# A change to a kernel

A Trainium2 kernel in raw Bass. Each change is traced through the code before it is run; then its result is given, and at the end why.

## The inputs

From the reference program:

~~~python
kernel_name = 'mk_cond_seq_d1_seqx_r2_a3c5b6'
~~~

The reference program's inputs, by name, type and shape:

~~~text
x: float32 [2, 2048, 576]
cond_1152: float32 [2, 576]
L0_cond_w_mod: float32 [576, 3456]
L0_cond_b_mod: float32 [3456]
L0_cond_w_qkv: float32 [576, 1728]
L0_cond_b_qkv: float32 [1728]
L0_cond_g_q: float32 [36]
L0_cond_g_k: float32 [36]
L0_cond_w_proj: float32 [576, 576]
L0_cond_b_proj: float32 [576]
L0_cond_w1: float32 [576, 2304]
L0_cond_b1: float32 [2304]
L0_cond_w2: float32 [2304, 576]
L0_cond_b2: float32 [576]
~~~

## The kernel

This version passes the check below. Parts that the changes do not touch are left out, as marked.

~~~python
import concourse.bass as bass
import numpy as np
from concourse import mybir
# ... lines 4 to 12 stand in the diff
AX = mybir.AxisListType
B, N, H = 2, 2048, 576
NH = 16
HD = H // NH
MLP = 4 * H
EPS = 1e-6
P = 128
KF = H // P
KT = H - KF * P
KC = KF + 1
CH = 512
TPC = CH // P
NCH = N // CH
NT = N // P
GH = 4
# ... lines 28 to 37 stand in the diff
HALF = H // 2
WS = 64.0
STEPS = NT // 2
UNITS = GH * NCH
LAG = 3
# ... lines 43 to 49 stand in the diff
    shape[axis] = n
    return v.broadcast_to(shape)
class Start:
    AHEAD = 2
    SLICED = KC + 1
    COLS = 3 * GW
    def __init__(self, nc, ctx, keep, place, ps, wq, xhi, x, c, w_mod, b_mod, w_qkv, b_qkv, g_q, g_k, b2, gates_dram):
        sb = lambda n, s, d, at: place("st_" + n, s, d, at)
        sem = lambda n: ctx.enter_context(nc.semaphore("st_" + n))
        self.nc, self.keep, self.ps, self.wq = nc, keep, ps, wq
        self.c, self.w_mod, self.b_mod, self.w_qkv, self.b_qkv = c, w_mod, b_mod, w_qkv, b_qkv
        self.g_q, self.g_k, self.b2, self.gates_dram = g_q, g_k, b2, gates_dram
# ... lines 62 to 79 stand in the diff
        self.lone_mean = sb("lone_mean", [P, 8], F32, 211072)
        self.c_loaded, self.small_loaded, self.b2_loaded = sem("c_loaded"), sem("small_loaded"), sem("b2_loaded")
        self.zeroed, self.exp_ready, self.silu_step, self.silu_ready = sem("zeroed"), sem("silu_exp"), sem("silu_step"), sem("silu_ready")
        self.gain_step, self.ident_zero, self.ident_done = sem("gain_step"), sem("ident_zero"), sem("ident_done")
# ... lines 84 to 88 left out
        self.blank, self.mean_ready, self.centred, self.high, self.low = sem("blank"), sem("mean"), sem("centred"), sem("high"), sem("low")
        self.ones_ready, self.stk_ready = sem("ones"), sem("stk_ready")
# ... lines 91 to 122 left out
        rows = self.gates_dram.rearrange("(b v n) -> b v n", b=B, v=3)
        for v, q, part in ((0, 0, 0), (1, 96, 0), (2, 96, 1)):
# ... lines 125 to 134 left out
        for p0, k, src in ((0, KF, tail), (KT, KF, tail), (0, KC, tail), (KT, KC, bias)):
# ... lines 136 to 139 left out
        part = lambda i, p0, p1: self.word[n][i][p0:p1, :].rearrange("p (t n) -> p t n", t=3)
        for k in range(KF):
            sp.dma_start(part(k, 0, P), self.of_group(self.w_qkv[k * P:(k + 1) * P, :], g)).then_inc(self.w_loaded, 16)
        for p0, i, src in ((0, KF, tail), (KT, KF, tail), (0, KC, tail), (KT, KC, bias)):
# ... lines 144 to 147 left out
        nc, sT, cT, eT, rT = self.nc, self.sT, self.cT, self.eT, self.rT
# ... lines 149 to 159 left out
        nc, keep, gain2, bound = self.nc, self.keep, self.gain2, self.bound
# ... lines 161 to 172 left out
        tiles = ([self.wm_first[:, k, :] for k in range(KC)],
                 [self.wm_low[:, k, :] for k in range(3)] + [self.wm_mid[:, :], self.wm_tail[:, :]])[s]
# ... lines 175 to 186 left out
        n, rows = 32 * (2, 4)[s], self.rows[s]
# ... lines 188 to 202 left out
        for v, add in ((0, 0.0), (1, 1.0)):
# ... lines 204 to 215 left out
        nc, mean = self.nc, self.mean[g]
# ... lines 217 to 238 left out
        st, cols, wq = self.stage[g], self.group_cols(g), self.wq
# ... lines 240 to 242 left out
        st, cols, wq = self.stage[g], self.group_cols(g), self.wq
# ... lines 244 to 246 left out
    def slice_at(self, G, u, late=0):
# ... lines 248 to 262 left out
        cols, word, wq = self.group_cols(self.AHEAD + n), self.word[n][i], self.wq
# ... lines 264 to 275 left out
        cols, word, wq = self.group_cols(self.AHEAD + n), self.word[n][i], self.wq
# ... lines 277 to 284 left out
def split_products(xhi, xlo, w, tokens, cols, bias=True):
    for k in range(KF):
        yield xhi[:, k, tokens], w[:, k, cols]
        yield xhi[:, k, tokens], w[:, KF + k, cols]
        yield xlo[:, k, tokens], w[:, k, cols]
    yield xhi[:, KF, tokens], w[:, 8, cols]
    if bias:
        yield xlo[0:97, KF, tokens], w[0:97, 9, cols]
    else:
        yield xlo[:, KF, tokens], w[:, 8, cols]
def attention_mlp(nc, keep, place, x, c, w_mod, b_mod, w_qkv, b_qkv, g_q, g_k, b2, sums_dram, den_dram, rden_dram, mods_dram, out, halves,
                  w_proj, b_proj, w1, b1, w2, gates_dram):
    with ExitStack() as ctx:
        sem = lambda n: ctx.enter_context(nc.semaphore("at_" + n))
        xf = x.rearrange("b n h -> (b n) h")
        GROUPS = B * NG
# ... lines 301 to 308 left out
        PARTS = ((0, 0, 4, 2, 0), (1, 0, 4, 4, 1), (2, 0, 2, 5, 2), (2, 2, 4, 6, 3), (3, 0, 1, 7, 4), (3, 1, 2, 8, 4), (3, 2, 3, 9, 5), (3, 3, 4, 10, 5))
        RAWS, STORED = 10, (4, 4, 2, 2, 2, 2)
        sb = lambda n, s, d, at: place("at_" + n, s, d, at)
        wq = sb("wq", [P, 10, 3 * H], F16, 0)
# ... lines 313 to 331 stand in the diff
        nmv = sb("nmv", [P, NT, 2], F32, 209664)
        nrstd = sb("nrstd", [P, 2, NT], F32, 209792)
        tssq = sb("tssq", [P, 2, QK], F32, 209920)
        diag = sb("diag", [P, P], F16, 209984)
        nmax = sb("nmax", [P, 1], F32, 210240)
        mv = sb("mv", [P, TPC, 2], F32, 210272)
        rstd = sb("rstd", [P, 2, TPC], F32, 210304)
# ... lines 339 to 345 stand in the diff
        acc = ps[:, 4:6, :].rearrange("p a n -> p (a n)")
        row_bank = lambda G: ps[:, 7 if G else 5, :]
        tile_pair = ps[:, 6:8, :].rearrange("p a n -> p (a n)")
        def tile_bank(X, c0, c1):
            return tile_pair[:, bass.ds((X % 2) * CH + c0, c1 - c0)]
        x_loaded = [sem("x_loaded0"), sem("x_loaded1")]
        stats_ready, mv_ready, var_ready, rstd_ready, y_ready = sem("stats"), sem("mv"), sem("var"), sem("rstd"), sem("y")
        xt_ready, aff_ready, xhi_ready, xlo_ready = sem("xt"), sem("aff"), sem("xhi"), sem("xlo")
        qkv_ready, raw_ready = sem("qkv"), sem("raw")
# ... lines 355 to 362 stand in the diff
        n_rows, n_hole, n_scaled, n_hat, n_hi, n_lo, n_turned = (
            sem("n_" + n) for n in ("rows", "hole", "scaled", "hat", "hi", "lo", "turned"))
        w_loaded, w_high, w_low, w_stored = sem("w_loaded"), sem("w_high"), sem("w_low"), sem("w_stored")
        SLICED = NG
        SLICES = Mlp.SLICES
        word = xy[:, 0:H].rearrange("p (a n) -> p a n", a=2)
        word_hi, word_lo = wq[:, 0:2, 0:HALF], wq[:, 2:4, 0:HALF]
# ... lines 370 to 378 stand in the diff
        hat_hi, hat_lo = ([t[:, e, HOLE:N] for t in hole] for e in range(2))
        hat_rows = [[t[:, e:e + 2, at:at + HALF] for t, e, at in zip(hole_later, es, (HOLE // 2, c, HOLE // 2))] for es, c in (((2, 4, 2), 0), ((4, 4, 4), HALF))]
# ... lines 381 to 393 left out
        def _(sp):
# ... lines 395 to 399 left out
            def turn_heads(m):
                t, i0, i1, _, n = PARTS[m]
# ... lines 402 to 426 left out
            for stored, tiles in zip(tq_stored, STORED):
                sp.wait_ge(stored, 16 * tiles)
            def store_sums(G, u):
                U = G * UNITS + u
# ... lines 431 to 439 stand in the diff
                sp.wait_ge(n_mv, r + 1)
                sp.dma_start(xy[:, 0:H], xf[N + r * P:N + r * P + P, :]).then_inc(n_loaded, 16)
# ... lines 442 to 444 left out
            def unit(G, u):
                U = G * UNITS + u
# ... lines 447 to 483 left out
                if 0 <= i < SLICES:
                    src, half, r0, cols = slices[i]
# ... lines 486 to 506 left out
            store_sums(GROUPS - 1, UNITS - 1)
            sp.wait_ge(oT_stored, OS * (GROUPS * UNITS + OT))
# ... lines 509 to 534 stand in the diff
                    pool.tensor_tensor(tssq[:, 1, :], tssq[:, 0, :], keep.head_eps[:, 0:QK], ALU.add).then_inc(t_msq, 1)
                pool.wait_ge(t_msq, X + 1)
                pool.tensor_tensor(tssq[:, 1, :], tssq[:, 1, :], keep.power[:, 0:QK], ALU.pow).then_inc(t_rstd, 1)
# ... lines 538 to 542 left out
            def power(m):
                t, i0, i1 = PARTS[m][0:3]
# ... lines 545 to 564 left out
            for k in range(KC):
                pool.wait_ge(aff_ready, k + 1)
                pool.tensor_copy(xhi[:, k, 0:CH], aff[:, k % 2, :]).then_inc(xhi_ready, 1)
                if k == 1:
# ... lines 569 to 589 stand in the diff
                    pool.wait_ge(n_mv, NT + 1)
                    pool.tensor_tensor(nrstd[:, 0, :], nmv[:, :, 1], keep.eps[:, 0:1].broadcast_to([P, NT]), ALU.add).then_inc(n_var, 1)
                    pool.wait_ge(n_var, 1)
                    pool.tensor_tensor(nrstd[:, 1, :], nrstd[:, 0, :], keep.power[:, 0:NT], ALU.pow).then_inc(n_rstd, 1)
                if (G in HAT_GROUPS and u == 0) or (G == HATS_IN and u == LATE_FROM):
# ... lines 595 to 598 left out
                    pool.tensor_scalar(scale_row[n], scale_row[n], 1.0, None, ALU.add).then_inc(n_hole, 1)
                if U + 1 < TILES:
                    tile_power(U + 1)
                if start.slice_at(G, u):
# ... lines 603 to 610 stand in the diff
            def tile_high(X):
                act.wait_ge(t_yg, X + 1)
                act.wait_ge(t_stored, 16 * X + 16)
                act.copy(tstk[:, :, 1:1 + HD], txc[:, :, :]).then_inc(t_high, 1)
            def tile_high_again():
                act.copy(tstk[:, 0:GH, 1 + 2 * HD:SW], txc[:, 0:GH, :])
# ... lines 617 to 632 stand in the diff
                act.copy(hat_hi[n][:, 0:H], xy[:, 0:H])
                act.copy(hat_hi[n][:, H:KC * P], xy[:, KF * P:H]).then_inc(n_hi, 1)
# ... lines 635 to 638 left out
            def unit(G, u, sliced=False):
                U = G * UNITS + u
                at_end = isinstance(u, int) and u == UNITS - 1
                first = isinstance(u, int) and U == 0
                X = U + 1
                tail, fresh = G < GROUPS - 1, G < GROUPS - 2 or (G == GROUPS - 2 and not at_end)
# ... lines 645 to 652 stand in the diff
                    elif s == 0:
                        act.wait_ge(start.gates_stored, 16 * 3 * B)
                    act.activation(p[:, s % NP, :], ps[:, 2 * (s % 2):2 * (s % 2) + 2, :].rearrange("p a n -> p (a n)"),
                                   ACT.Exp).then_inc(exp_done, 1)
                    if tail and s == 1:
# ... lines 658 to 664 stand in the diff
                    if hat_in(G, u):
# ... lines 666 to 688 left out
            def raw(n):
                t, i0, i1 = (n // 2, 2 * (n % 2), 2 * (n % 2) + 2) if n < RAWS - TPC else (NCH - 1, n - RAWS + TPC, n - RAWS + TPC + 1)
                act.wait_ge(qkv_ready, n + 1)
                if t >= 2 and i0 == 0:
# ... lines 693 to 700 stand in the diff
                if m:
                    act.wait_ge(ssq_ready, m)
                act.activation(sq[:, i0:i1, :], xc[:, t % 2, i0:i1, :, :].rearrange("p i e d -> p i (e d)"), ACT.Square).then_inc(sq_ready, 1)
            def high(m):
                t, i0, i1 = PARTS[m][0:3]
# ... lines 706 to 710 left out
                part, heads = stk[:, t % 2, i0:i1, :, :], xc[:, t % 2, i0:i1, :, :]
# ... lines 712 to 773 left out
            for G in range(GROUPS):
# ... lines 775 to 791 left out
                else:
                    with act.Fori(0, sliced) as u:
                        unit(G, u, True)
# ... lines 795 to 801 stand in the diff
            def tile_sum(X):
                dve.wait_ge(t_sq, X + 1)
                nc.vector.tensor_reduce(tssq[:, 0, :], txc[:, :, :], AX.X, ALU.add).then_inc(t_ssq, 1)
                if isinstance(X, int) and X in EPS_BY_POOL:
# ... lines 806 to 814 left out
            def tile_low(X):
                dve.wait_ge(t_high, 2 * X + 2)
                for e, at in ((0, 1 + HD), (GH, 1 + 2 * HD)):
                    last = nc.vector.tensor_tensor(tstk[:, e:e + GH, at:at + HD], txc[:, e:e + GH, :], tstk[:, e:e + GH, 1:1 + HD], ALU.subtract)
                last.then_inc(t_low, 1)
# ... lines 820 to 825 stand in the diff
                    return 2 * (u - half)
                if isinstance(u, int) and s in (0, 1) and half < G * UNITS + u <= UNITS:
                    return 2 * (G * UNITS + u - half) - 1
# ... lines 829 to 843 left out
            def unit(G, u, sliced=False):
                U = G * UNITS + u
                at_end = isinstance(u, int) and u == UNITS - 1
                first = isinstance(u, int) and U == 0
                X = U + 1
                tail, fresh = G < GROUPS - 1, G < GROUPS - 2 or (G == GROUPS - 2 and not at_end)
# ... lines 850 to 857 stand in the diff
                        tile_low(U)
# ... lines 859 to 1024 left out
            for G in range(GROUPS):
# ... lines 1026 to 1044 left out
                else:
                    with dve.Fori(0, sliced) as u:
                        unit(G, u, True)
# ... lines 1048 to 1053 stand in the diff
            def scores(G, U, h, qc, s):
# ... lines 1055 to 1090 stand in the diff
                    n = t * KC + k
# ... lines 1092 to 1098 left out
            def product(t, i):
# ... lines 1100 to 1103 left out
                t0 = (t * TPC + i) * P
                ops = list(split_products(xhi, xlo, wq, slice(t0, t0 + P), slice(None)))
# ... lines 1106 to 1155 left out
            pe.wait_ge(start.cols_ready, 2)
            tile_products(0, 0, 1, range(0, 14))
# ... lines 1158 to 1192 stand in the diff
                    with pe.Fori(0, GH * NT) as n:
                        g, h, i = G * GH * NT + n, n // NT, n % NT
                        if G == 0:
                            pe.wait_ge(raw_ready, RAWS)
# ... lines 1197 to 1207 left out
                        last.then_inc(g_scores, 1)
                        pe.wait_ge(g_diag, g + 1)
# ... lines 1210 to 1226 stand in the diff
    while f < end:
        h, d = f // HD, f % HD
        heads = (end - f) // HD if d == 0 else 0
        width = heads * HD if heads else min(HD - d, end - f)
# ... lines 1231 to 1237 stand in the diff
    CHUNKS = B * NCH
# ... lines 1239 to 1253 stand in the diff
        sb = lambda n, s, d, at: place("ml_" + n, s, d, at)
        sem = lambda n: ctx.enter_context(nc.semaphore("ml_" + n))
        self.nc, self.keep, self.ps, self.ends = nc, keep, ps, ends
        self.xf = x.rearrange("b n h -> (b n) h")
        self.outf = out.rearrange("b n h -> (b n) h")
        self.sums_dram, self.den_dram, self.rden_dram, self.gates_dram = sums_dram, den_dram, rden_dram, gates_dram
# ... lines 1260 to 1262 left out
        self.ohi = sb("ohi", [P, KC, CH], F16, 52992)
        self.olo = sb("olo", [P, KC, CH], F16, 58112)
        held = sb("held", [P, 2 * 3 * CH], F32, 63232)
        self.tok = held[:, 0:TPC * KC * P].rearrange("p (i n) -> p i n", i=TPC)
        self.slot = held[:, :].rearrange("p (s v n) -> p s v n", s=2, v=3)
        self.xhi = sb("xhi", [P, KC, CH], F16, 75520)
        self.xlo = sb("xlo", [P, KC, CH], F16, 80640)
        self.aff = sb("aff", [P, 2, CH], F32, 85760)
        self.gates = sb("gates", [P, B, 3, H], F32, 89856)
        self.part = sb("part", [P, 2, H], F32, 103680)
# ... lines 1273 to 1279 left out
        self.mv = sb("mv", [P, TPC, 2], F32, 209344)
        self.rstd = sb("rstd", [P, 2, TPC], F32, 209376)
# ... lines 1282 to 1288 stand in the diff
        self.xt_ready, self.aff_ready, self.xhi_ready, self.xlo_ready = (
            sem("xt"), sem("aff"), sem("xhi"), sem("xlo"))
        self.up_ready, self.gelu_done, self.hhi_ready, self.hlo_ready, self.out_ready = (
            sem("up"), sem("gelu"), sem("hhi"), sem("hlo"), sem("outr"))
        self.gates_loaded, self.b1_loaded = sem("gates_loaded"), sem("b1_loaded")
        self.blank, self.wp_loaded, self.w1_loaded, self.w2_loaded = sem("blank"), sem("wp_loaded"), sem("w1_loaded"), sem("w2_loaded")
# ... lines 1295 to 1301 stand in the diff
    def total(self, k):
        return self.slot[:, k % 2, 0, :]
# ... lines 1304 to 1317 left out
    def load_sums(self, sp, J, ks):
        for k in ks:
            rows = P if k < KF else KT
            loaded = self.held_loaded[k % 2]
# ... lines 1322 to 1330 stand in the diff
    def load_x(self, sp, J):
        sp.wait_ge(self.stored, 16 * J if J else 16)
        sp.dma_start(self.x1[:, (J % 2) * TPC:(J % 2 + 1) * TPC, :],
                     self.xf[J * CH:(J + 1) * CH, :].rearrange("(i p) n -> p i n", p=P)).then_inc(self.x_loaded, 16)
    def load_wp(self, sp):
        wp, rows = self.wp, lambda half, r0, r1: self.halves.wp[half, r0:r1, :]
        for half in range(2):
# ... lines 1338 to 1341 left out
        for half, row in ((0, 64), (1, 96)):
            sp.dma_start(wp[row:row + 1, 9, :], rows(half, H, H + 1)).then_inc(self.wp_loaded, 16)
    def load_w1(self, sp):
        w1, rows = self.w1, lambda half, r0, r1: self.halves.w1[half, r0:r1, :]
        for half in range(2):
            sp.dma_start(w1[:, half * KF:(half + 1) * KF, :], rows(half, 0, KF * P).rearrange("(k p) n -> p k n", p=P)).then_inc(self.w1_loaded, 16)
            for odd in range(2):
                side = (half + odd) % 2
# ... lines 1350 to 1352 left out
        for half in range(2):
# ... lines 1354 to 1359 left out
    def sync_early(self, sp, u):
        ends = self.ends
        if u == 0:
            sp.wait_ge(ends.t_mm, self.TILES)
            sp.wait_ge(ends.t_stored, 16 * self.TILES + 16)
            sp.wait_ge(ends.scores_ready, (self.UNITS_DONE - UNITS) * STEPS)
            sp.wait_ge(self.rden_stored, 16)
# ... lines 1367 to 1373 stand in the diff
                sp.dma_start(self.b1col[:, :], self.b1.rearrange("(f p) -> p f", p=P)).then_inc(self.b1_loaded, 16)
# ... lines 1375 to 1389 left out
        for J in range(self.CHUNKS - 1):
# ... lines 1391 to 1399 left out
        last = self.CHUNKS - 1
# ... lines 1401 to 1416 left out
        for J in range(self.CHUNKS):
# ... lines 1418 to 1449 left out
    def scalar(self, act):
        def gelu(J, f):
# ... lines 1452 to 1454 left out
            act.activation(self.g32[:, f % 2, :], self.up_bank(f), ACT.Gelu_apprx_tanh, bias=self.b1col[:, f:f + 1],
                           scale=1.0 / WS).then_inc(self.gelu_done, 1)
        act.wait_ge(self.b1_loaded, 16)
        for J in range(self.CHUNKS):
            more = J + 1 < self.CHUNKS
            for f in range(FT):
                gelu(J, f)
                if more and f in self.HIGH_AT:
                    self.high_o(act, J + 1, self.HIGH_AT[f])
# ... lines 1464 to 1474 stand in the diff
        dve.wait_ge(self.ohi_ready, J * KC + k + 1)
        self.nc.vector.tensor_tensor(self.olo[0:rows, k, :], self.total(k)[0:rows, :], self.ohi[0:rows, k, :], ALU.subtract).then_inc(self.olo_ready, 1)
# ... lines 1477 to 1479 left out
    def vector_early(self, dve, u, s):
        if u == 0 and s == 2:
# ... lines 1482 to 1489 stand in the diff
            self.low_o(dve, 0, self.LOW_IN[u])
# ... lines 1491 to 1496 left out
        if u in self.NORMAL_IN:
# ... lines 1498 to 1508 left out
            if s == 5:
                dve.wait_ge(self.first_rstd, i + 1)
                row = self.x1[:, i, :]
# ... lines 1512 to 1522 left out
        gate = self.gates[:, b, v, :].rearrange("p (h n) -> p h n", h=2)
        self.nc.vector.tensor_tensor(self.part[:, i % 2, :].rearrange("p (h n) -> p h n", h=2), pair, gate, ALU.mult).then_inc(self.pair_taken, 1)
    def add_part(self, dve, J, i, r, after):
        row = self.x1[:, (J % 2) * TPC + i, :]
# ... lines 1527 to 1531 left out
    def vector(self, dve):
        nc, keep = self.nc, self.keep
# ... lines 1534 to 1582 left out
        for J in range(self.CHUNKS):
            more = J + 1 < self.CHUNKS
            for f in range(FT):
                if J == 0 and f == FT - 1:
                    dve.wait_ge(self.rden_stored, 16 * B)
# ... lines 1588 to 1596 stand in the diff
                project(J + 1, TPC + 2 * TPC * J)
            down(J, (2 * TPC if more else TPC) + 2 * TPC * J, more)
# ... lines 1599 to 1606 left out
    def tensor_early(self, pe, u, s):
        if u in self.PROJECT_IN and self.PROJECT_AT[s]:
            i, (n0, n1) = self.PROJECT_IN[u], self.PROJECT_AT[s]
            ops = list(split_products(self.ohi, self.olo, self.wp, slice(i * P, (i + 1) * P), slice(0, H)))
# ... lines 1611 to 1628 left out
    def tensor(self, pe):
        nc, keep, ends = self.nc, self.keep, self.ends
        def by_token(i, r, ops, awaited=None):
# ... lines 1632 to 1700 left out
        for J in range(self.CHUNKS):
            more = J + 1 < self.CHUNKS
# ... lines 1703 to 1706 left out
class Keep:
    def __init__(self, ctx, nc):
        sb = lambda n, s, d: ctx.enter_context(nc.sbuf_tensor(n, s, d))
# ... lines 1710 to 1712 left out
        self.eps = sb("eps", [P, TPC], F32)
        self.head_eps = sb("head_eps", [P, TPC * QK], F32)
        self.gate = sb("gate", [P, 28], F32)
        self.ones16 = sb("ones16", [P, 1], F16)
        self.gain = sb("gain", [P, HD], F32)
# ... lines 1718 to 1724 stand in the diff
    halves = Halves(nc.dram_tensor("w_proj_halves", (2, H + 1, H), F16, kind="Internal").ap(),
                    nc.dram_tensor("w1_halves", (2, H, MLP), F16, kind="Internal").ap(),
                    nc.dram_tensor("w2_halves", (2, MLP, H), F16, kind="Internal").ap())
    with ExitStack() as ctx:
        keep = Keep(ctx, nc)
        def place(name, shape, dtype, at):
            with ExitStack() as one:
                if at:
                    one.enter_context(nc.sbuf_tensor(name + "_below", [P, at // 4], F32))
                return one.enter_context(nc.sbuf_tensor(name, shape, dtype))
# ... lines 1735 to 1738 left out
def kernel(**inputs):
# ... lines 1740 to 1750 left out
    gates_dram = nc.dram_tensor("gates_row", (B * 3 * H,), F32, kind="Internal").ap()
    dit_block(nc, *args, out, o_dram, gates_dram)
    return _run(nc, [arrays], core_ids=[0]).results[0]["out_0"]
~~~

## The check

Each version is built for the chip and then run in the instruction-level simulator with its race detector on. The run must end, and the outputs must be finite and agree with the reference within bounds. A version can fail by a data race, a semaphore race, a deadlock, NaN or inf, wrong values, a read of memory that it has not written, or a refusal by the build. The simulator fills memory that was never written with NaN and refuses most reads of bytes that still belong to an earlier tile.

## Change 1, to the kernel above

~~~diff
--- before.py
+++ after.py
@@ -4,9 +4,7 @@
 from collections import namedtuple
 from contextlib import ExitStack
 F32 = mybir.dt.float32
-F32R = mybir.dt.float32r
 F16 = mybir.dt.float16
-BF16 = mybir.dt.bfloat16
 I32 = mybir.dt.int32
 ALU = mybir.AluOpType
 ACT = mybir.ActivationFunctionType
@@ -28,10 +26,8 @@
 NG = NH // GH
 GW = GH * HD
 QK = 2 * GH
-VW = 2 * HD + 1
-VP = VW + 1
 RW = HD + 1
-RP = RW + 1
+HP = P // 2
 SW = 3 * HD + 1
 SP = 112
 FT = MLP // P
@@ -43,7 +39,7 @@
 NP = 4
 SAFE = 64.0
 OT = 2
-OS = 3 * 16
+OS = 2 * 16
 def bcast(ap, axis, n):
     v = ap.unsqueeze(axis)
     shape = list(v.shape)
@@ -62,18 +58,18 @@
         self.wm_first = sb("wm_first", [P, KC, 2 * H], F32, 75520)
         self.wm_low = sb("wm_low", [P, 3, 4 * H], F32, 75520)
         self.wm_mid = sb("wm_mid", [P, 4 * H], F32, 117504)
-        self.wm_tail = sb("wm_tail", [P, 4 * H], F32, 126720)
+        self.wm_tail = sb("wm_tail", [P, 4 * H], F32, 127232)
         self.rows = (sb("rows_first", [P, KC * P], F32, 103168), sb("rows_rest", [P, KC * P], F32, 207104))
         self.gate_rows = sb("gate_rows", [P, 2, H], F32, 159488)
         self.b2_rows = sb("b2_rows", [P, H], F32, 164096)
-        self.sT = sb("sT", [P, KC, 32], F32, 156928)
-        self.cT, self.eT, self.rT = (sb(n, [P, KC, B], F32, 157568 + 64 * i) for i, n in enumerate(("cT", "eT", "rT")))
-        self.gain2 = sb("gain2", [P, 2, HD], F32, 157760)
-        self.bound = sb("bound", [P, 2], F32, 158080)
-        self.mean = [sb(f"mean{g}", [P, self.SLICED * 8], F32, 158144 + 192 * g) for g in range(self.AHEAD)]
-        self.stage = [sb(f"stage{g}", [P, self.SLICED, self.COLS], F32, (126720, 192256)[g]) for g in range(self.AHEAD)]
+        self.sT = sb("sT", [P, KC, 32], F32, 157440)
+        self.cT, self.eT, self.rT = (sb(n, [P, KC, B], F32, 158080 + 64 * i) for i, n in enumerate(("cT", "eT", "rT")))
+        self.gain2 = sb("gain2", [P, 2, HD], F32, 158272)
+        self.bound = sb("bound", [P, 2], F32, 158592)
+        self.mean = [sb(f"mean{g}", [P, self.SLICED * 8], F32, 158656 + 192 * g) for g in range(self.AHEAD)]
+        self.stage = [sb(f"stage{g}", [P, self.SLICED, self.COLS], F32, (127232, 192256)[g]) for g in range(self.AHEAD)]
         self.tails, self.bias_hi = xhi[:, 0, N - CH:N - CH + self.COLS], xhi[:, 1, N - CH:N - CH + self.COLS]
-        later = self.later = [sb(f"later{g}", [P, QK, N // 2], F32, at) for g, at in ((2, 126720), (3, 75520))]
+        later = self.later = [sb(f"later{g}", [P, QK, N // 2], F32, at) for g, at in ((2, 127232), (3, 75520))]
         self.word = [[t[:, i, N // 4:N // 4 + self.COLS] for i in range(self.SLICED)] for t in later]
         self.word_hi = [t[:, QK - 1, N // 4:N // 4 + self.COLS // 2].bitcast(F16) for t in later]
         self.lone = sb("lone", [P, 8], F32, 211040)
@@ -313,19 +309,17 @@
         xhi = sb("xhi", [P, KC, N], F16, 34560)
         xlo = sb("xlo", [P, KC, N], F16, 55040)
         qk_even = sb("qk_even", [P, QK, N], F16, 75520)
-        v32 = sb("v32", [P, 2 * NT, GH, HD], F32, 108288)
-        qk_odd = sb("qk_odd", [P, QK, N], F16, 126720)
-        stk = sb("stk", [P, 2, TPC, QK, P], F16, 126720)
-        sq = sb("sq", [P, TPC, 2 * GW], F32, 143104)
-        xc = sb("xc", [P, 2, TPC, QK, HD], F32, 147712)
-        p = sb("p", [P, NP, 2 * CH], F32, 159488)
-        plo = sb("plo", [P, NP, 2 * CH], F32R, 175872)
+        v32 = sb("v32", [P, 2 * NT, GH, RW], F32, 108288)
+        qk_odd = sb("qk_odd", [P, QK, N], F16, 127232)
+        stk = sb("stk", [P, 2, TPC, QK, P], F16, 127232)
+        sq = sb("sq", [P, TPC, 2 * GW], F32, 143616)
+        xc = sb("xc", [P, 2, TPC, QK, HD], F32, 148224)
+        p = sb("p", [P, NP, 2 * CH], F32, 160000)
         xin = sb("xin", [P, 2 * TPC, H], F32, 159488)
         y = sb("y", [P, TPC, KC * P], F32, 177920)
         aff = sb("aff", [P, 2, CH], F32, 188160)
-        v16 = sb("v16", [P, 2, NT, VP], F16, 192256)
-        vr = sb("vr", [P, 2, NT, RP], F32R, 196992)
-        oT = sb("oT", [VW, CH], F32, 201856)
+        half = sb("half", [RW, CH], F32, 196992)
+        oT = sb("oT", [RW, CH], F32, 201856)
         tstk = sb("tstk", [P, QK, P], F16, 203904)
         txc = sb("txc", [P, QK, HD], F32, 205952)
         xy = sb("xy", [P, KC * P], F32, 207104)
@@ -339,7 +333,6 @@
         ssq = sb("ssq", [P, 2, 2, TPC * QK], F32, 210336)
         stats = sb("stats", [P, TPC, 2, 6], F32, 210848)
         nstats = stats[:, 0, :, :]
-        pgate = keep.gate[:, 16:20]
         qkT = (qk_even, qk_odd)
         ps = ctx.enter_context(nc.psum_tensor("at_ps", [P, 8, 512], F32))
         mm_bank = lambda i: ps[:, i, :]
@@ -355,8 +348,8 @@
         sq_ready, ssq_ready, msq_ready, hrstd_ready = sem("sq"), sem("ssq"), sem("msq"), sem("hrstd")
         yn_ready, yg_ready, high_ready, low_ready = sem("yn"), sem("yg"), sem("high"), sem("low")
         tq_stored = [sem(f"tq_stored{n}") for n in range(len(STORED))]
-        scores_ready, exp_done, plo_ready, pv_done = sem("scores"), sem("exp"), sem("plo"), sem("pv")
-        oT_ready, oT_stored = sem("oT"), sem("oT_stored")
+        scores_ready, exp_done, pv_done = sem("scores"), sem("exp"), sem("pv")
+        half_ready, oT_ready, oT_stored = sem("half"), sem("oT"), sem("oT_stored")
         t_mm, t_sq, t_ssq, t_msq, t_rstd, t_yn, t_yg, t_high, t_low, t_stored = (
             sem("t_" + n) for n in ("mm", "sq", "ssq", "msq", "rstd", "yn", "yg", "high", "low", "stored"))
         n_loaded, n_stats, n_mv, n_var, n_rstd = (sem("n_" + n) for n in ("loaded", "stats", "mv", "var", "rstd"))
@@ -370,9 +363,8 @@
         slices = ([(w_proj[k * P:min((k + 1) * P, H), :], halves.wp, k * P, slice(0, H)) for k in range(KC)] + [(b_proj.unsqueeze(0), halves.wp, H, slice(0, H))] +
                   [(w1[k * P:min((k + 1) * P, H), c0:c0 + H], halves.w1, k * P, slice(c0, c0 + H)) for c0 in range(0, MLP, H) for k in range(KC)] +
                   [(w2[f * P:(f + 1) * P, :], halves.w2, f * P, slice(0, H)) for f in range(FT)])
-        vh_ready, head_ready, first_head = sem("vh"), sem("head"), sem("first_head")
         g_scores, g_max, g_diag, g_row, g_done = sem("g_scores"), sem("g_max"), sem("g_diag"), sem("g_row"), sem("g_done")
-        ends = Ends(t_mm, t_yn, t_stored, scores_ready, head_ready, pv_done, exp_done, oT_ready, oT_stored)
+        ends = Ends(t_mm, t_yn, t_stored, scores_ready, pv_done, exp_done, oT_ready, oT_stored)
         start = Start(nc, ctx, keep, place, ps, wq, xhi, x, c, w_mod, b_mod, w_qkv, b_qkv, g_q, g_k, b2, gates_dram)
         rest = Mlp(nc, ctx, keep, place, ps, ends, x, sums_dram, den_dram, rden_dram, out, halves, b1, gates_dram)
         hole, hole_later = [qkT[(HATS_IN + 1) % 2], qkT[HATS_IN % 2], qkT[HATS_IN % 2]], [start.later[HATS_IN % 2], start.later[1 - HATS_IN % 2], start.later[1 - HATS_IN % 2]]
@@ -431,9 +423,8 @@
                 C, h = (G // NG) * NCH + u % NCH, (G % NG) * GH + u // NCH
                 sp.wait_ge(oT_ready, U + 1 + OT)
                 sp.wait_ge(oT_stored, OS * (U + OT))
-                for part, p0 in ((0, 0), (1, RW)):
-                    sp.dma_start(sums_dram[part, bass.ds(C, 1), bass.ds(h * HD, HD), :].rearrange("c d t -> (c d) t"),
-                                 oT[p0:p0 + HD, :]).then_inc(oT_stored, 16)
+                sp.dma_start(sums_dram[bass.ds(C, 1), bass.ds(h * HD, HD), :].rearrange("c d t -> (c d) t"),
+                             oT[0:HD, :]).then_inc(oT_stored, 16)
                 sp.dma_start(den_dram[bass.ds(C, 1), bass.ds(h, 1), :].rearrange("c h t -> (c h) t"),
                              oT[HD:RW, :]).then_inc(oT_stored, 16)
             def load_row(r):
@@ -509,26 +500,6 @@
             rest.sync(sp)
         @block.gpsimd
         def _(pool):
-            gate = lambda n: pool.tensor_tensor(pgate[:, n:n + 1], keep.eps[:, 0:1], keep.eps[:, 0:1], ALU.add)
-            def head(Hh):
-                part, h = (Hh // GH) % 2, Hh % GH
-                v = v32[:, part * NT:(part + 1) * NT, h, :]
-                pool.wait_ge(pv_done, max(Hh - 1, 0) * NCH * STEPS + 1)
-                gate(0)
-                pool.tensor_copy(vr[:, Hh % 2, :, 0:HD], v)
-                pool.tensor_copy(v16[:, Hh % 2, :, 0:HD], v).then_inc(vh_ready, 1)
-                pool.wait_ge(vh_ready, Hh)
-                gate(1)
-                pool.tensor_tensor(v16[:, Hh % 2, :, RW:VW], v, v16[:, Hh % 2, :, 0:HD], ALU.subtract).then_inc(head_ready, 1)
-            def head_of(n, t0, t1):
-                v, tiles = v32[:, t0:t1, 0, :], slice(t0, t1)
-                pool.wait_ge(raw_ready, RAWS if t1 == NT else 2 * t1 // TPC)
-                gate(2)
-                pool.tensor_copy(vr[:, 0, tiles, 0:HD], v)
-                pool.tensor_copy(v16[:, 0, tiles, 0:HD], v).then_inc(first_head, 1)
-                pool.wait_ge(first_head, 2 * n + 1)
-                gate(1)
-                pool.tensor_tensor(v16[:, 0, tiles, RW:VW], v, v16[:, 0, tiles, 0:HD], ALU.subtract).then_inc(first_head, 1)
             def tile_power(X):
                 if X in EPS_BY_POOL:
                     pool.wait_ge(t_ssq, X + 1)
@@ -569,21 +540,17 @@
                     rstd_of(1)
             rstd_of(2)
             power(0)
-            pool.wait_ge(start.low, 2)
-            pool.memset(v16[:, :, :, HD:HD + 1], 1.0)
-            pool.memset(vr[:, :, :, HD:HD + 1].bitcast(F32), 1.0).then_inc(start.ones_ready, 1)
             rstd_of(3)
             pool.wait_ge(start.rows_ready, 2)
             for a in range(2):
                 pool.memset(stk[:, a, :, 0:GH, 0:1], 0.0)
                 pool.memset(stk[:, a, :, GH:QK, 0:1], 1.0)
                 pool.memset(stk[:, a, :, :, SW:P], 0.0).then_inc(start.stk_ready, 1)
+            pool.memset(v32[:, :, :, HD:RW], 1.0).then_inc(start.ones_ready, 1)
             power(1)
-            head_of(0, 0, NT // 2)
             for m in range(2, len(PARTS)):
                 power(m)
             tile_power(0)
-            head_of(1, NT // 2, NT)
             for U in range(GROUPS * UNITS):
                 G, u = U // UNITS, U % UNITS
                 if U == RSTD_IN * UNITS:
@@ -603,8 +570,6 @@
                     start.centre_word(pool, *start.slice_at(G, u))
                 if G == GROUPS - 1:
                     rest.gpsimd_early(pool, u)
-                if u % NCH == 2 and U // NCH + 1 < B * NH:
-                    head(U // NCH + 1)
             rest.gpsimd(pool)
         @block.scalar
         def _(act):
@@ -617,16 +582,12 @@
                 act.copy(tstk[:, GH:QK, 1 + HD:1 + 2 * HD], txc[:, GH:QK, :]).then_inc(t_high, 1)
             def tile_v(X, row):
                 act.wait_ge(t_mm, X + 1)
-                act.activation(v32[:, bass.ds(row, 1), :, :].rearrange("p a h d -> p (a h d)"), tile_bank(X, 2 * GW, 3 * GW),
+                act.activation(v32[:, bass.ds(row, 1), :, 0:HD].rearrange("p a h d -> p (a h) d"), tile_bank(X, 2 * GW, 3 * GW).rearrange("p (h d) -> p h d", d=HD),
                                ACT.Copy, scale=1.0 / WS)
             def tile_square(X):
                 act.wait_ge(t_low, X + 1)
                 act.wait_ge(t_high, 2 * X + 1)
                 act.activation(txc[:, :, :].rearrange("p e d -> p (e d)"), tile_bank(X, 0, 2 * GW), ACT.Square).then_inc(t_sq, 1)
-            def keep_oT(U):
-                act.wait_ge(pv_done, U * STEPS + 1)
-                act.wait_ge(oT_stored, (U + 1) * OS)
-                act.copy(oT[:, :], acc[0:VW, bass.ds(((U + 1) % 2) * CH, CH)]).then_inc(oT_ready, 1)
             def hat_high(n, r):
                 act.wait_ge(n_hat, r + 1)
                 act.wait_ge(n_turned, 32 * r + 32)
@@ -645,8 +606,6 @@
                 row = (G % 2) * NT if at_end else ((G + 1) % 2) * NT + u + 1
                 for s in range(STEPS):
                     n = U * STEPS + s
-                    if s == LAG and not first:
-                        keep_oT(U)
                     act.wait_ge(scores_ready, n + 1)
                     if not first or s >= NP:
                         act.wait_ge(pv_done, n + 1 - NP + 1)
@@ -658,7 +617,7 @@
                         tile_high(U)
                     if tail and s == 2:
                         tile_high_again()
-                    if fresh and s == 2:
+                    if fresh and s == (4 if at_end else 2):
                         tile_v(X, row)
                     if fresh and s == 4:
                         tile_square(X)
@@ -693,8 +652,8 @@
                     act.wait_ge(low_ready, t - 1)
                     act.wait_ge(high_ready, 2 * t - 2)
                 act.copy(xc[:, t % 2, i0:i1, :, :].rearrange("p i e d -> p i (e d)"), ps[:, i0:i1, 0:2 * GW])
-                act.activation(v32[:, t * TPC + i0:t * TPC + i1, :, :].rearrange("p i h d -> p i (h d)"),
-                               ps[:, i0:i1, 2 * GW:3 * GW], ACT.Copy, scale=1.0 / WS).then_inc(raw_ready, 1)
+                act.activation(v32[:, t * TPC + i0:t * TPC + i1, :, 0:HD],
+                               ps[:, i0:i1, 2 * GW:3 * GW].rearrange("p i (h d) -> p i h d", d=HD), ACT.Copy, scale=1.0 / WS).then_inc(raw_ready, 1)
             def square(m):
                 t, i0, i1, raws, _ = PARTS[m]
                 act.wait_ge(raw_ready, raws)
@@ -795,7 +754,6 @@
                     with act.Fori(sliced, UNITS - 1) as u:
                         unit(G, u)
                 unit(G, UNITS - 1, sliced == UNITS)
-            keep_oT(GROUPS * UNITS)
             rest.scalar(act)
         @block.vector
         def _(dve):
@@ -820,6 +778,13 @@
             def word_lower(i):
                 dve.wait_ge(w_high, i + 1)
                 nc.vector.scalar_tensor_tensor(out=word_lo, in0=word, scalar=WS, in1=word_hi, op0=ALU.mult, op1=ALU.subtract).then_inc(w_low, 1)
+            def keep_sums(U):
+                bank = bass.ds(((U + 1) % 2) * CH, CH)
+                dve.wait_ge(pv_done, U * STEPS + 1)
+                nc.vector.tensor_copy(half[:, :], acc[HP:HP + RW, bank]).then_inc(half_ready, 1)
+                dve.wait_ge(half_ready, U)
+                dve.wait_ge(oT_stored, (U + 1) * OS)
+                nc.vector.tensor_tensor(oT[:, :], acc[0:RW, bank], half[:, :], ALU.add).then_inc(oT_ready, 1)
             def stats_row(G, u, s):
                 half = UNITS // 2
                 if G == STATS_IN and isinstance(u, int) and u >= half and s in (4, 5):
@@ -850,8 +815,8 @@
                 for s in range(STEPS):
                     n = U * STEPS + s
                     dve.wait_ge(exp_done, n + 3)
-                    high = p[:, s % NP, :].bitcast(BF16).rearrange("p (n t) -> p n t", t=2)[:, :, 1]
-                    nc.vector.tensor_tensor(plo[:, s % NP, :], p[:, s % NP, :], high, ALU.subtract).then_inc(plo_ready, 1)
+                    if s == LAG and not first:
+                        keep_sums(U)
                     if tail and s == 0:
                         tile_normal(U)
                     if tail and s == 2:
@@ -1048,6 +1013,7 @@
                     for u in range(sliced, UNITS - 1):
                         unit(G, u)
                 unit(G, UNITS - 1, sliced == UNITS)
+            keep_sums(GROUPS * UNITS)
             rest.vector(dve)
         @block.tensor
         def _(pe):
@@ -1055,36 +1021,34 @@
                 pe.wait_ge(exp_done, U * STEPS + s + 1)
                 qk = qkT[G % 2]
                 for a in range(2):
-                    last = nc.tensor.matmul(ps[:, 2 * (s % 2) + a, :], qk[0:SW, GH + h, (2 * s + a) * P:(2 * s + a + 1) * P],
-                                            qk[0:SW, h, bass.ds(qc * CH, CH)], start=True, stop=True)
+                    for c in range(0, P, HP):
+                        key = (2 * s + a) * P + c
+                        last = nc.tensor.matmul(ps[c:c + HP, 2 * (s % 2) + a, :], qk[0:SW, GH + h, key:key + HP],
+                                                qk[0:SW, h, qc * CH:(qc + 1) * CH], start=True, stop=True)
                 last.then_inc(scores_ready, 1)
-            def sums(U, h, s):
-                pe.wait_ge(plo_ready, U * STEPS + s + 1)
+            def sums(G, U, h, s):
+                pe.wait_ge(exp_done, U * STEPS + s + 3)
+                bank = slice((U % 2) * CH, (U % 2 + 1) * CH)
                 for a in range(2):
-                    high = p[:, s % NP, a * CH:(a + 1) * CH].bitcast(BF16).rearrange("p (n t) -> p n t", t=2)[:, :, 1]
-                    nc.tensor.matmul(acc[0:VW, bass.ds((U % 2) * CH, CH)],
-                                     v16[:, h % 2, 2 * s + a, 0:VW], high,
-                                     start=(s == 0 and a == 0), stop=False, skip_group_check=True)
-                    last = nc.tensor.matmul(acc[0:RW, bass.ds((U % 2) * CH, CH)],
-                                            vr[:, h % 2, 2 * s + a, 0:RW],
-                                            plo[:, s % NP, a * CH:(a + 1) * CH],
-                                            start=False, stop=(s == STEPS - 1 and a == 1), skip_group_check=True)
+                    last = nc.tensor.matmul(acc[a * HP:a * HP + RW, bank], v32[:, (G % 2) * NT + 2 * s + a, h, :], p[:, s % NP, a * CH:(a + 1) * CH],
+                                            start=(s == 0), stop=(s == STEPS - 1))
                 last.then_inc(pv_done, 1)
             def tile_products(X, t, G, some):
-                ops = list(split_products(xhi, xlo, wq, bass.ds(t * P, P), slice(None)))
-                g = G % NG
+                halves_of = [list(split_products(xhi, xlo, wq, slice(t * P + c, t * P + c + HP), slice(None))) for c in range(0, P, HP)]
+                g, count = G % NG, len(halves_of[0])
                 if some.start == 0:
-                    if isinstance(t, int) and t == 0 and G in (1, 2, 3):
+                    if t == 0 and G in (1, 2, 3):
                         pe.wait_ge(*((start.low, 2) if G == 1 else (start.w_low, start.SLICED * (G - 1))))
-                    if not isinstance(X, int) or X >= 2:
+                    if X >= 2:
                         pe.wait_ge(t_yn, X)
                     if G == NG:
                         pe.wait_ge(n_turned, 32 * t + 64)
                 for n in some:
-                    l, rhs = ops[n]
-                    last = nc.tensor.matmul(tile_bank(X, 0, 3 * GW), l, rhs[:, g * 3 * GW:(g + 1) * 3 * GW],
-                                            start=(n == 0), stop=(n == len(ops) - 1))
-                if some.stop == len(ops):
+                    for c, ops in zip(range(0, P, HP), halves_of):
+                        l, rhs = ops[n]
+                        last = nc.tensor.matmul(tile_bank(X, 0, 3 * GW)[c:c + HP], l, rhs[:, g * 3 * GW:(g + 1) * 3 * GW],
+                                                start=(n == 0), stop=(n == count - 1))
+                if some.stop == count:
                     last.then_inc(t_mm, 1)
             def turn(t, ks):
                 for k in ks:
@@ -1158,35 +1122,29 @@
             tile_products(1, 1, 1, range(0, 14))
             pe.wait_ge(start.gain_step, 4)
             pe_unsafe = pe.value_load(keep.unsafe[0:1, 0:1], min_val=0, max_val=1)
-            def attend(G, h, qc):
-                u = h * NCH + qc
-                U = G * UNITS + u
-                fixed = isinstance(qc, int)
-                first, at_end = fixed and U == 0, fixed and u == UNITS - 1
+            def attend(G, u):
+                h, qc, U = u // NCH, u % NCH, G * UNITS + u
+                at_end = u == UNITS - 1
                 fresh = G < GROUPS - 2 or (G == GROUPS - 2 and not at_end)
                 for s in range(STEPS):
-                    if first and s == 0:
+                    if U == 0 and s == 0:
                         pe.wait_ge(raw_ready, RAWS)
                         pe.wait_ge(start.ones_ready, 1)
-                    if first and (s in (0, 2) or s >= 4):
+                    if U == 0 and (s in (0, 2) or s >= 4):
                         n = s // 2 if s < 4 else s - 2
                         pe.wait_ge(tq_stored[n], 16 * STORED[n])
-                    if fixed and u == 0 and G and s == 0:
+                    if u == 0 and G and s == 0:
                         pe.wait_ge(t_stored, 16 * G * NT + 16)
                     scores(G, U, h, qc, s)
-                    if first and s in (LAG, STEPS - 1):
-                        pe.wait_ge(first_head, 2 if s == LAG else 4)
-                    elif s == LAG and fixed:
-                        pe.wait_ge(head_ready, G * GH + h)
                     if s == LAG:
                         pe.wait_ge(oT_ready, U - 1 + OT)
                     if s >= LAG:
-                        sums(U, h, s - LAG)
-                    elif not first:
-                        sums(U - 1, (h - 1) % GH if fixed and qc == 0 else h, s - LAG + STEPS)
-                    if fresh and s < 2 and not first:
+                        sums(G, U, h, s - LAG)
+                    elif U:
+                        sums((U - 1) // UNITS, U - 1, (U - 1) % UNITS // NCH, s - LAG + STEPS)
+                    if fresh and s < 2 and U:
                         tile_products(U + 1, 0 if at_end else u + 1, G + (2 if at_end else 1), range(7 * s, 7 * s + 7))
-                    if G == GROUPS - 1 and fixed:
+                    if G == GROUPS - 1:
                         rest.tensor_early(pe, u, s)
             for G in range(GROUPS):
                 with pe.If(pe_unsafe > 0):
@@ -1210,17 +1168,10 @@
                         nc.tensor.matmul(row_bank(G)[0:1, 0:P], keep.ones16[:, 0:1], diag[:, :], start=True, stop=True).then_inc(g_row, 1)
                     pe.wait_ge(g_done, (G + 1) * GH * NT)
                     pe.nop()
-                if G == GROUPS - 1:
-                    for u in range(UNITS):
-                        attend(G, u // NCH, u % NCH)
-                    continue
-                for h in range(GH):
-                    attend(G, h, 0)
-                    with pe.Fori(1, NCH if h + 1 < GH else NCH - 1) as qc:
-                        attend(G, h, qc)
-                attend(G, GH - 1, NCH - 1)
+                for u in range(UNITS):
+                    attend(G, u)
             for s in range(STEPS - LAG, STEPS):
-                sums(GROUPS * UNITS - 1, GH - 1, s)
+                sums(GROUPS - 1, GROUPS * UNITS - 1, GH - 1, s)
             rest.tensor(pe)
 def head_rows(k):
     f, end = k * P, min((k + 1) * P, H)
@@ -1231,7 +1182,7 @@
         yield f - k * P, f - k * P + width, h, max(heads, 1)
         f += width
 Halves = namedtuple("Halves", "wp w1 w2")
-Ends = namedtuple("Ends", "t_mm t_yn t_stored scores_ready head_ready pv_done exp_done oT_ready oT_stored")
+Ends = namedtuple("Ends", "t_mm t_yn t_stored scores_ready pv_done exp_done oT_ready oT_stored")
 class Mlp:
     UNITS_DONE = B * NG * UNITS
     TILES = (B * NG - 1) * NT
@@ -1239,15 +1190,15 @@
     DW = NH * N // P
     SLICES = KC + 1 + KC * (MLP // H) + FT
     DEN_IN, INVERT_IN = 12, 14
-    ADD_IN, LOW_IN = ({u: k for k, u in enumerate(at)} for at in ((1, 3, 4, 5, 7), (2, 4, 5, 6, 8)))
+    MULTIPLY_IN, LOW_IN = ({u: k for k, u in enumerate(at)} for at in ((1, 3, 4, 5, 7), (2, 4, 5, 6, 8)))
     SUMS_AT = {2: 2, 4: 3, 5: 4}
-    MULTIPLY_IN = HIGH_IN = ADD_IN
+    HIGH_IN = MULTIPLY_IN
     PROJECT_IN = {9 + i: i for i in range(TPC)}
     PROJECT_AT = (None, None, (0, 3), (3, 6), (6, 8), (8, 10), (10, 12), (12, 14))
     NORMAL_IN = {10 + i: i for i in range(TPC)}
     TURN_IN = 14
     TURN_AT, AFFINE_AT, LOW_X_AT = ({s: k for k, s in enumerate(at)} for at in ((0, 1, 3, 4, 6), (1, 2, 4, 5, 7), (2, 3, 5, 6)))
-    ADD_AT, HIGH_AT, LOW_AT = ({f + at: k for k, f in enumerate((1, 4, 8, 11, 14))} for at in (0, 1, 2))
+    MULTIPLY_AT, HIGH_AT, LOW_AT = ({f + at: k for k, f in enumerate((1, 4, 8, 11, 14))} for at in (0, 1, 2))
     LATE = 4
     WITH_DOWN = ((0, 1), (2, 3), (4,), ())
     def __init__(self, nc, ctx, keep, place, ps, ends, x, sums_dram, den_dram, rden_dram, out, halves, b1, gates_dram):
@@ -1282,7 +1233,7 @@
         self.b1col = sb("b1col", [P, FT], F32, 209408)
         self.held_loaded, self.x_loaded, self.stored = [sem("held_loaded0"), sem("held_loaded1")], sem("x_loaded"), sem("stored")
         self.den_loaded, self.rden_ready, self.rden_stored = sem("den_loaded"), sem("rden"), sem("rden_stored")
-        self.added, self.o_ready, self.ohi_ready, self.olo_ready = sem("added"), sem("o"), sem("ohi"), sem("olo")
+        self.o_ready, self.ohi_ready, self.olo_ready = sem("o"), sem("ohi"), sem("olo")
         self.pair_ready, self.pair_taken, self.x1_ready = sem("pair"), sem("pair_taken"), sem("x1r")
         self.stats_ready, self.mv_ready, self.var_ready, self.rstd_ready, self.y_ready, self.x1b_ready = (
             sem("stats"), sem("mv"), sem("var"), sem("rstd"), sem("y"), sem("x1b"))
@@ -1295,7 +1246,7 @@
         self.first_stats, self.first_mv, self.first_var, self.first_rstd, self.first_y = (
             sem("first_stats"), sem("first_mv"), sem("first_var"), sem("first_rstd"), sem("first_y"))
         sides = lambda k: (0,) if k < KF else (0, KT)
-        loads = [len(sides(k)) * (2 + len(list(head_rows(k)))) for k in range(KC)]
+        loads = [len(sides(k)) * (1 + len(list(head_rows(k)))) for k in range(KC)]
         self.sides = sides
         self.per_chunk = [sum(loads[a::2]) for a in range(2)]
         self.so_far = [sum(loads[k % 2:k + 1:2]) for k in range(KC)]
@@ -1322,9 +1273,8 @@
             if k >= 2:
                 sp.wait_ge(self.olo_ready, J * KC + k - 1)
             for side in self.sides(k):
-                for part in range(2):
-                    sp.dma_start(self.slot[side:side + rows, k % 2, part, :],
-                                 self.sums_dram[part, J:J + 1, k * P:k * P + rows, :].rearrange("c d t -> (c d) t")).then_inc(loaded, 16)
+                sp.dma_start(self.slot[side:side + rows, k % 2, 0, :],
+                             self.sums_dram[J:J + 1, k * P:k * P + rows, :].rearrange("c d t -> (c d) t")).then_inc(loaded, 16)
                 for p0, p1, h, heads in head_rows(k):
                     den = self.rden_dram[J:J + 1, h:h + heads, :].rearrange("c h t -> (c h) t")
                     sp.dma_start(self.slot[side + p0:side + p1, k % 2, 2, :], bcast(den, 1, (p1 - p0) // heads)).then_inc(loaded, 16)
@@ -1367,7 +1317,7 @@
             self.load_sums(sp, 0, (0, 1))
             self.load_wp(sp)
         if u == 1:
-            sp.wait_ge(ends.head_ready, B * NH - GH - 1)
+            sp.wait_ge(ends.pv_done, (self.UNITS_DONE - UNITS) * STEPS + 1)
             self.load_x(sp, 0)
             sp.dma_start(self.gates[:, :, :, :].rearrange("p b v n -> p (b v n)"), bcast(self.gates_dram, 0, P)).then_inc(self.gates_loaded, 16)
             with self.nc.allow_non_contiguous_dma(reason="a short vector"):
@@ -1464,11 +1414,8 @@
             if more:
                 for k in range(KC):
                     self.affine(act, J + 1, k)
-    def add_o(self, dve, J, k):
+    def multiply_o(self, dve, J, k):
         dve.wait_ge(self.held_loaded[k % 2], 16 * (self.per_chunk[k % 2] * J + self.so_far[k]))
-        self.nc.vector.tensor_tensor(self.total(k), self.total(k), self.slot[:, k % 2, 1, :], ALU.add).then_inc(self.added, 1)
-    def multiply_o(self, dve, J, k):
-        dve.wait_ge(self.added, J * KC + k + 1)
         self.nc.vector.tensor_tensor(self.total(k), self.total(k), self.slot[:, k % 2, 2, :], ALU.mult).then_inc(self.o_ready, 1)
     def low_o(self, dve, J, k):
         rows = P if k < KF else KT
@@ -1482,8 +1429,6 @@
             dve.wait_ge(self.ends.t_mm, self.TILES)
             self.nc.vector.memset(self.wp[64:P, 9, :], 0.0).then_inc(self.blank, 1)
             self.nc.vector.memset(self.olo[64:P, KF, :], 1.0)
-        if u in self.ADD_IN and s == 3:
-            self.add_o(dve, 0, self.ADD_IN[u])
         if u in self.MULTIPLY_IN and s == 5:
             self.multiply_o(dve, 0, self.MULTIPLY_IN[u])
         if u in self.LOW_IN and s == 1:
@@ -1588,9 +1533,8 @@
                 hidden(J, f)
                 if J == 0 and f == FT // 2:
                     self.invert_den(dve, 1)
-                if more and f in self.ADD_AT:
-                    self.add_o(dve, J + 1, self.ADD_AT[f])
-                    self.multiply_o(dve, J + 1, self.ADD_AT[f])
+                if more and f in self.MULTIPLY_AT:
+                    self.multiply_o(dve, J + 1, self.MULTIPLY_AT[f])
                 if more and f in self.LOW_AT:
                     self.low_o(dve, J + 1, self.LOW_AT[f])
             if more:
@@ -1718,7 +1662,7 @@
         self.unsafe = sb("unsafe", [P, 1], I32)
         self.cols = sb("cols", [P, B, 4, KC], F32)
 def dit_block(nc, x, c, w_mod, b_mod, w_qkv, b_qkv, g_q, g_k, w_proj, b_proj, w1, b1, w2, b2, out, o_dram, gates_dram):
-    sums_dram = nc.dram_tensor("head_sums", (2, B * NCH, H, CH), F32, kind="Internal").ap()
+    sums_dram = nc.dram_tensor("head_sums", (B * NCH, H, CH), F32, kind="Internal").ap()
     den_dram = nc.dram_tensor("head_den", (B * NCH, NH, CH), F32, kind="Internal").ap()
     rden_dram = nc.dram_tensor("head_rden", (B * NCH, NH, CH), F32, kind="Internal").ap()
     mods_dram = nc.dram_tensor("mod_rows", (2, H), F32, kind="Internal").ap()
~~~

### Trace

1. Hunks in order.
- F32R, BF16, VW, VP and RP go; HP=64 arrives; OS goes from 48 to 32.
- Start buffers from 126720 up to the means move by 512 bytes, as do qk_odd, stk, sq, xc and p. v32 gains a column (RW=37). plo, v16 and vr go; half arrives at 196992; oT has 37 rows.
- Semaphores: plo, vh, head and first_head go, half_ready arrives. store_sums makes two DMAs.
- Pool: head and head_of go, and ones are memset into v32.
- ACT: keep_oT goes, the v32 writes are strided, and tile_v moves to s=4 at a group's end.
- DVE: the plo subtract goes and keep_sums arrives.
- PE: scores, sums and tile_products use 64-column halves; loops are unrolled.
- Mlp: add_o goes, with one sums DMA per side, and load_x waits on pv_done.

2. Addresses. v32 takes 32·4·37·4 = 18944 bytes, 108288..127232. qk_odd is 127232..160000 and p 160000..176384. stk ends at 143616, sq at 148224, xc at 157440. sT ends at 158080, gain2 at 158560 (bound starts at 158592), the means at 159040. half is 196992..199040 and oT 201856..203904. No total grows.

3. Does v32 now hit live weights? Rows 0..15 end at 117760, while wm_mid begins at 117504, so raw row 15 lands on wm_mid. For t>=2, raw waits `low_ready, t - 1` and `high_ready, 2 * t - 2`. Those values need stk, which Pool clears after `start.rows_ready, 2`. The kernel's print shows wm_mid and wm_tail in the same s=1 list of tiles, and stk already lies on wm_tail. Row 15 comes after that chain. The ones memset follows the same rows_ready wait on Pool, and ones and data occupy different bytes.

4. qk_odd's last 512 bytes lie on xin and gate_rows at 159488. They are e=7, tokens 1792..2047, filled by tiles 14 and 15. ACT waits `start.gates_stored, 16 * 3 * B` in the first unit, and the xin chunks are consumed before the raws that PE awaits. Tile 14 comes many units later.

5. half lies on stage[1] (192256..202624). The first keep_sums waits for pv_done, and PE passed `start.low, 2` in `tile_products(0, 0, 1, ...)` before any sums. The stage is finished by then.

6. sums geometry. a=0 writes acc[0:37] (quadrants 0 and 1), a=1 writes acc[64:101] (quadrants 2 and 3), both with start at s=0. Could the second start wipe the first group's bits? The Trainium skill's PSUM page clears per bank × written quadrants and calls groups in different quadrants of one bank independent. No bit is lost. Both operands are plain fp32 with K=128, M=37, N=512, one bank. tile_products has the same split at 0 and 64, 432 columns, its K=97 op included. Scores write c=0 and c=64 for both banks, covering all 128 partitions before ACT reads.

7. p's slots. exp n raises exp_done to n+3 (the old DVE wait on exp n), and sums waits U*8+s+3, so exp n has ended. ACT waits pv_done n-2 before refilling; sums n-4 gives (n-4)+2 = n-2. No other reader of p remains.

8. keep_sums. For U=1: pv_done 9 is all eight steps of unit 0. The copy reads acc[64:101] of bank 0, half_ready becomes 1, the wait for 1 separates write from read, and oT_stored 2·32 permits oT. The add has one PSUM and one SBUF input, both starting in partition 0. Middle U=50: pv_done 401, half_ready 50, oT_stored 51·32. Last U=128: pv_done 1025, called after the loop. PE in unit U waits oT_ready U-1+2, which is keep_sums(U-1), before reusing that bank; DVE in unit U reads the other one. The next copy into half waits on pv_done that passed through the previous oT_ready. The local `half` in stats_row is its own name.

9. Is there a cycle? DVE at s=3 needs exp of step 3 and sums of unit U-1, which PE issues at s=0..2. PE's wait at s=3 is on keep_sums(U-1), already behind. SP stores unit U-1 after oT_ready U+2. Nothing closes a loop. The seed increments of oT_stored are in omitted lines; all printed waits use OS, two DMAs give 32.

10. v32 is now read by PE directly. Who orders tile_v before sums? At u=0 PE waits `t_stored, 16 * G * NT + 16`. tile_high(X) waits 16*X+16, so one seed of 16 exists and G=1 means tiles 0..15 are stored. A store follows high, yg, t_sq(X), and tile_square follows tile_v on ACT, whose queue is strict FIFO. Head reads removed from Pool leave no gap.

11. WAR on v32. In unit u of G, ACT writes row u+1 of the other half at s=2. At (G,0) PE is still reading tiles 10..15 of G-1, and row 1 is not among them. Row 10 comes at u=9. At the group's end the row is tile 0 of the current half, read by sums(U,0). At s=4, ACT has waited pv_done U·8+2, exactly that step. The delay to s=4 is needed and enough, and it stays before tile_square, so the bank release through t_yn still covers it.

12. Access patterns: v32 (a h) merges with steps 148 and 37; raw uses i, h, d on both sides. PSUM reads by ACT are fp32.

13. Mlp. Loads count 1 + heads per side, matching the loop. multiply_o waits held_loaded directly, slot 2 still holds rden. load_x(0) now waits pv_done 112·8+1 = 897, the end of group 6's sums. x1's address is not printed, but that wait frees v32's first half. The later x1 load comes behind `oT_stored, OS * (GROUPS * UNITS + OT)`, which needs the last keep_sums. SP's 897 is reached at PE unit 112, s=2, without SP's help.

14. Weighing. No fault was found. The riskiest access is tile_v into tile 0 of the live half, closed by ACT's pv_done wait at s=4; next is the pair of groups per bank, closed by quadrant independence. What remains open is omitted placements and seed increments. The forecast is a pass.

Verdict before the run: it passes the check (chance of passing: 82 in 100).

### Result

The version failed with a data race.

~~~text
RaceCondition: Single-core race (core 0)
WRITE(at_half) without proper synchronization with prior op READ(at_half) which is DVE instruction #1246, but this WRITE is only synchronized with DVE instructions through #1245.
Prior Instruction I-8687 : DVE TensorTensor wait:S[at_oT_stored]>=3584 out=[dt.float32@at_oT_set:[[512, 37], [1, 512]]] in=[dt.float32@at_ps_set+2048:[[4096, 37], [1, 512]], dt.float32@at_half_set:[[512, 37], [1, 512]]] op=AluOpType.add  update:S[at_oT]++1
Current Instruction I-8736 : DVE TensorCopy wait:S[at_pv]>=897 out=[dt.float32@at_half_set:[[512, 37], [1, 512]]] in=[dt.float32@at_ps_set+264704:[[4096, 37], [1, 512]]]  update:S[at_half]++1
~~~

## Trying a fix

The current write of `half` is the TensorCopy with `wait:S[at_pv]>=897`. As 897 = 112·8+1, it is `keep_sums(112)`. The prior read is the add with `wait:S[at_oT_stored]>=3584`; 3584 = 112·32, so it is `keep_sums(111)`. Step 8 claims the copy's pv_done passed through the previous oT_ready, which is off by one unit. Counting the seed of one, 897 is reached by unit 111's last sums, issued at s=2 of unit 112. PE waits for `oT_ready, U - 1 + OT`, here 113, only at s=3. Unit 111's wait covers `keep_sums(110)`. Earlier groups likely get their order from the tile work, which stops with `tail`. The new two-instruction `keep_sums` set this off. The copy needs proof that the previous add ended. The `oT_stored` wait, which already follows the copy, gives it: SP stores unit 110 only after `oT_ready` 113. Moving it up adds no new condition.

~~~diff
--- before.py
+++ after.py
@@ -782,7 +782,7 @@
                 bank = bass.ds(((U + 1) % 2) * CH, CH)
                 dve.wait_ge(pv_done, U * STEPS + 1)
+                dve.wait_ge(oT_stored, (U + 1) * OS)
                 nc.vector.tensor_copy(half[:, :], acc[HP:HP + RW, bank]).then_inc(half_ready, 1)
                 dve.wait_ge(half_ready, U)
-                dve.wait_ge(oT_stored, (U + 1) * OS)
                 nc.vector.tensor_tensor(oT[:, :], acc[0:RW, bank], half[:, :], ALU.add).then_inc(oT_ready, 1)
             def stats_row(G, u, s):
~~~

For U=112 the copy now follows oT_stored 3584, reached only after SP has seen oT_ready 113, the increment of the previous add. The same chain holds for every later U, including 128. Counts and space stay as they are, and no deadlock is new, because the add needed the same value and nothing waits on the copy alone. The remaining risk is a fault hidden behind this one, in group 7 or the Mlp's omitted placements. Chance of passing: 82 in 100.

The patched version passed the check.

The run confirms that moving the `oT_stored` wait above the copy cures the fault for the check, with no second fault behind it; the patched version was not run on a chip. One number above is wrong: for U=112 the moved wait is for (112+1)·32 = 3616; 3584 is the wait of `keep_sums(111)`. SP's store of unit 110 completes the 3616, and that store follows `oT_ready` 113, so the argument stands. The seeds of `oT_ready` and `oT_stored` stand in left-out lines and were inferred from the printed waits. The copy now also waits for SP's store of unit U-2, more than `half` needs, so their overlap is given up; a wait for `oT_ready, U - 1 + OT` before the copy would name the add itself.

## Why change 1 failed

The deciding rule is the message's: issue order on DVE is no synchronization. Before the change there was no `half`; one ACT copy filled `oT`, behind its `oT_stored` wait.

A chip is likely unharmed. The Trainium skill's VectorE page gives a model in which a PSUM input starting in another quadrant holds an instruction until earlier ones finish. The add reads PSUM from partition 0, the copy from 64, so the copy, or something between, is held. Not run.

On a chip. Only the checker objects to this; by the code and the pages no harm to the result on a chip follows (not run).

The trace in hindsight. Step 8 went wrong: "The next copy into half waits on pv_done that passed through the previous oT_ready." The order on PE was assumed, not placed against `if s == LAG: pe.wait_ge(oT_ready, U - 1 + OT)`.

The two-bank accumulator tolerates the one-unit lag, since each bank is reused every second unit; the single `half` does not. Step 8 checked the bank and the copy-to-add order correctly, then gave the buffer the bank's protection. Step 14 ranked this pair nowhere. The patched version leaves the bank waits as they were.

To carry over. When a single scratch buffer is added beside a double-buffered accumulator, list the overwrite of the scratch against its last read, even when both are on the same engine, and count which unit's completion the awaited semaphore value proves, placing each PE wait before or after the increment in issue order.
